# A change to a kernel

A Trainium2 kernel in raw Bass. Each change is traced through the code before it is run; then its result is given, and at the end why.

## The inputs

The reference program's inputs, by name, type and shape:

~~~text
x: float32 [32, 56, 128]
ctx_1024: float32 [32, 1500, 128]
L0_attn_Wq: float32 [128, 128]
L0_attn_Wk: float32 [128, 128]
L0_attn_Wv: float32 [128, 128]
L0_attn_Wa: float32 [128, 16]
L0_attn_Wg: float32 [128, 128]
L0_attn_Wo: float32 [128, 128]
L0_attn_A_log: float32 [16]
L0_attn_dt_bias: float32 [16]
L0_attn_rms_w: float32 [8]
L0_xattn_Wq: float32 [128, 128]
L0_xattn_bq: float32 [128]
L0_xattn_Wk: float32 [128, 128]
L0_xattn_bk: float32 [128]
L0_xattn_Wv: float32 [128, 128]
L0_xattn_bv: float32 [128]
L0_ffn_Wr: float32 [8, 128]
L0_ffn_Wg: float32 [8, 512, 128]
L0_ffn_Wu: float32 [8, 512, 128]
L0_ffn_Wd: float32 [8, 128, 512]
L1_attn_wq: float32 [128, 128]
L1_attn_wk: float32 [128, 128]
L1_attn_wv: float32 [128, 128]
L1_attn_wo: float32 [128, 128]
L1_xattn_Wq: float32 [128, 128]
L1_xattn_bq: float32 [128]
L1_xattn_Wk: float32 [128, 128]
L1_xattn_bk: float32 [128]
L1_xattn_Wv: float32 [128, 128]
L1_xattn_bv: float32 [128]
L1_xattn_Wo: float32 [128, 128]
L1_xattn_bo: float32 [128]
L1_ffn_router_w: float32 [128, 8]
L1_ffn_w1: float32 [8, 128, 512]
L1_ffn_b1: float32 [8, 512]
L1_ffn_w2: float32 [8, 512, 128]
L1_ffn_b2: float32 [8, 128]
L1_ffn_sw1: float32 [128, 512]
L1_ffn_sb1: float32 [512]
L1_ffn_sw2: float32 [512, 128]
L1_ffn_sb2: float32 [128]
~~~

## The kernel

This version passes the check below. Parts that the changes do not touch are left out, as marked.

~~~python
from contextlib import ExitStack
import numpy as np
import concourse.bass as bass
from concourse import mybir
F32 = mybir.dt.float32
F32R = mybir.dt.float32r
ALU = mybir.AluOpType
ACT = mybir.ActivationFunctionType
AX_X = mybir.AxisListType.X
B, L, D = 32, 56, 128
NT = B * L
S = 1500
H, DH = 16, 8
G, HG = 4, 4
# ... lines 15 to 17 left out
ST, SW = 12, S // 12
SB = 500
# ... lines 20 to 75 left out
    def inc(self, instruction):
        instruction.then_inc(self.sem, 1)
    def wait(self, engine, slot, k=None):
        k = self.per if k is None else k
        engine.wait_ge(self.sem, slot * self.per + (self.CREDIT * self.per + k))
def give(engine, *flows):
    for f in flows:
        engine.sem_inc(f.sem, f.CREDIT * f.per)
def rolled(engine, n, slot, lag=None, slot2=None):
# ... lines 85 to 106 left out
def normalize(g, tag):
    nc = g.nc
    with ExitStack() as ctx:
        sem = lambda n: g.semaphore(f"{tag}_{n}")
        sq = ctx.enter_context(nc.sbuf_tensor(f"{tag}_sq", [128, NT], F32))
        sd = ctx.enter_context(nc.sbuf_tensor(f"{tag}_sd", [128, NT], F32))
        mean_done, centred, squared, var_done, logged, rooted, normed = (
            sem(n) for n in ("mean", "centred", "squared", "var", "logged", "rooted", "normed"))
# ... lines 115 to 123 left out
        def _(act):
            for c in range(CH):
                act.wait_ge(centred, c + 1)
                nc.scalar.activation(chunk(sq, c), chunk(g.xn, c), ACT.Square).then_inc(squared, 1)
            for c in range(CH):
                act.wait_ge(var_done, c + 1)
                nc.scalar.activation(chunk(sd, c), g.bank(4 + c)[:, 0:CW], ACT.Ln, bias=g.eps_ln[:, 0:1]).then_inc(logged, 1)
# ... lines 131 to 133 left out
        def _(dve):
            for c in range(CH):
                dve.wait_ge(mean_done, c + 1)
                nc.vector.tensor_tensor(chunk(g.xn, c), chunk(g.xt, c), g.bank(c)[:, 0:CW], ALU.subtract).then_inc(centred, 1)
            for c in range(CH):
                dve.wait_ge(rooted, c + 1)
                nc.vector.tensor_tensor(chunk(g.xn, c), chunk(g.xn, c), chunk(sd, c), ALU.mult).then_inc(normed, 1)
            dve.wait_ge(normed, CH)
# ... lines 142 to 165 left out
def retention(g):
    nc, c_ = g.nc, g.c
    with ExitStack() as ctx:
        sem = lambda n: g.semaphore(f"ret_{n}")
# ... lines 170 to 180 left out
        with nc.Block() as block:
            @block.tensor
            def _(pe):
# ... lines 184 to 187 left out
                for c in range(CH):
# ... lines 189 to 191 left out
                    nc.tensor.matmul(g.bank(1)[:, 0:CW], g.w["Wk"][:], chunk(g.xn, c), start=True, stop=True).then_inc(projected, 1)
# ... lines 193 to 197 left out
            def _(act):
# ... lines 199 to 203 left out
                nc.scalar.activation(t1[:], t1[:], ACT.Ln, bias=1.0).then_inc(s_step, 1)
# ... lines 205 to 208 left out
                nc.scalar.activation(decay[:], t1[:], ACT.Ln, bias=g.eps_alpha[:, 0:1]).then_inc(s_step, 1)
                for c in range(CH):
# ... lines 211 to 214 left out
                    nc.scalar.copy(chunk(xk[:, 0, :], c), chunk(g.xn, c)).then_inc(copied, 1)
# ... lines 216 to 218 left out
            def _(dve):
                dve.wait_ge(a_done, 1)
                z_in = g.bank(7)[:, 0:PAIRS * H].rearrange("p (a h) -> p a h", h=H)
                nc.vector.tensor_tensor(t0[:], z_in, spread(g.w["dt_bias"][:], 1, PAIRS), ALU.add).then_inc(v_step, 1)
                dve.wait_ge(s_step, 4)
                nc.vector.scalar_tensor_tensor(out=t0[:], in0=t0[:], scalar=0.0, in1=t1[:], op0=ALU.max, op1=ALU.add).then_inc(v_step, 1)
# ... lines 225 to 227 left out
                for c in range(CH):
# ... lines 229 to 232 left out
                    nc.vector.reciprocal(r, r).then_inc(inv, 1)
# ... lines 234 to 240 left out
        vs = [sb(f"vs{u}", [128, D]) for u in range(2)]
# ... lines 242 to 245 left out
        parted, spreadq, dmade, v_out, v_copied, d_out, exped, masked, scored, weighed, pved, own, reduced = (
            flow(n) for n in ("parted", "spreadq", "dmade", "v_out", "v_copied", "d_out", "exped", "masked", "scored",
                              "weighed", "pved", "own", "reduced"))
        with nc.Block() as block:
# ... lines 250 to 260 left out
            def _(pe):
                give(pe, v_out, d_out, scored, pved)
                def slot(p, u, h):
                    parted.wait(pe, p)
                    v_copied.wait(pe, p - 1)
# ... lines 266 to 269 left out
                    exped.wait(pe, p - 1)
                    for k in range(2):
                        mm = nc.tensor.matmul(g.ps[:, 2 + k, 0:CW], c_["after"], dm[u][:, 8 * k:8 * k + 8, :], start=True, stop=True)
# ... lines 273 to 280 left out
                def lag(p, u, h):
                    weighed.wait(pe, p)
                    v_copied.wait(pe, p)
                    own.wait(pe, p - 1)
# ... lines 285 to 293 left out
            def _(act):
                give(act, v_copied, exped)
                def slot(p, u, h):
                    v_out.wait(act, p)
# ... lines 298 to 304 left out
            def _(dve):
# ... lines 306 to 312 left out
                def slot2(p, u, h):
                    exped.wait(dve, p)
# ... lines 315 to 320 left out
                def lag(p, u, h):
# ... lines 322 to 325 left out
                    own.wait(dve, p)
# ... lines 327 to 333 left out
        with nc.Block() as block:
            @block.tensor
            def _(pe):
                for c in range(CH):
                    nc.tensor.matmul(g.bank(c)[:, 0:CW], g.w["Wg"][:], chunk(g.xn, c), start=True, stop=True).then_inc(gate_out, 1)
                for c in range(CH):
                    pe.wait_ge(squared2, c + 1)
                    nc.tensor.matmul(g.bank(4 + c)[:, 0:CW], c_["head_mean"], chunk(sq1, c), start=True, stop=True).then_inc(meaned, 1)
# ... lines 342 to 345 left out
            def _(act):
# ... lines 347 to 351 left out
                for c in range(CH):
                    act.wait_ge(meaned, c + 1)
                    nc.scalar.activation(chunk(sq2, c), g.bank(4 + c)[:, 0:CW], ACT.Ln, bias=g.eps_rms[:, 0:1]).then_inc(logged2, 1)
# ... lines 355 to 357 left out
            def _(dve):
# ... lines 359 to 365 left out
                for c in range(CH):
                    dve.wait_ge(projected2, c + 1)
                    nc.vector.tensor_tensor(chunk(g.xt, c), chunk(g.xt, c), g.bank(c)[:, 0:CW], ALU.add).then_inc(added, 1)
                dve.wait_ge(added, CH)
def project_back(g, tag, weight, source, bias=None):
# ... lines 371 to 389 left out
def context_attention(g):
    nc, c_ = g.nc, g.c
    scale = 1.0 / float(np.float32(D) ** 0.5)
    with ExitStack() as ctx:
        sem = lambda n: g.semaphore(f"ctx_{n}")
# ... lines 395 to 398 left out
        q_out, q_done, k_out, k_done = sem("q_out"), sem("q_done"), sem("k_out"), sem("k_done")
        with nc.Block() as block:
            @block.tensor
            def _(pe):
                for c in range(CH):
                    nc.tensor.matmul(g.bank(c)[:, 0:CW], g.w["XWq"][:], chunk(g.xn, c), start=True, stop=True).then_inc(q_out, 1)
# ... lines 405 to 408 left out
            def _(dve):
                for c in range(CH):
                    dve.wait_ge(q_out, c + 1)
                    nc.vector.tensor_scalar(chunk(qq[:, 0, :], c), g.bank(c)[:, 0:CW], g.w["Xbq"][:, 0:1], None, ALU.add).then_inc(q_done, 1)
                dve.wait_ge(q_done, CH)
            @block.scalar
            def _(act):
                for c in range(CH):
                    act.wait_ge(k_out, c + 1)
                    nc.scalar.copy(chunk(qq[:, 1, :], c), g.bank(4 + c)[:, 0:CW]).then_inc(k_done, 1)
                act.wait_ge(k_done, CH)
        cx = [[sb(f"cx{u}{k}", [SW, ST, D]) for k in range(2)] for u in range(2)]
        ct = [sb(f"ct{k}", [128, 3, SB]) for k in range(2)]
# ... lines 422 to 426 left out
        parted, turned, c_copied, scored, peaked, exped, divided, p_turned, p_copied, pved, z_copied = (
            flow(n, k) for n, k in (("parted", 1), ("turned", 6), ("c_copied", 6), ("scored", 1), ("peaked", 3), ("exped", 1),
                                    ("divided", 2), ("p_turned", 3), ("p_copied", 3), ("pved", 1), ("z_copied", 1)))
        with nc.Block() as block:
# ... lines 431 to 440 left out
            def _(pe):
# ... lines 442 to 467 left out
                def slot2(p, u, h):
                    parted.wait(pe, p)
                    c_copied.wait(pe, p)
                    exped.wait(pe, p - 1)
# ... lines 472 to 480 left out
            def _(act):
# ... lines 482 to 487 left out
                def slot2(p, u, h):
                    peaked.wait(act, p)
                    p_turned.wait(act, p - 2)
                    exped.inc(nc.scalar.activation(pr[u][:].rearrange("p (n s) -> p n s", n=3), g.ps[:, 4:7, 0:SB], ACT.Exp,
                                                   bias=small[:, u, 2:3], scale=scale, accum_out=small[:, u, 3:4]))
                rolled(act, PAIRS, slot, None, slot2)
            @block.vector
            def _(dve):
# ... lines 496 to 499 left out
                def lag(p, u, h):
                    exped.wait(dve, p)
# ... lines 502 to 512 left out
                def slot2(p, u, h):
                    scored.wait(dve, p)
                    exped.wait(dve, p - 2)
                    c = g.bank(6)[:, SB + 4:SB + 5]
                    peaked.inc(nc.vector.tensor_reduce(small[:, u, 0:1], g.ps[:, 4:7, 0:SB], mybir.AxisListType.XY, ALU.max))
                    peaked.wait(dve, p, 1)
                    peaked.inc(nc.vector.tensor_tensor(small[:, u, 1:2], small[:, u, 0:1], c, ALU.add))
                    peaked.wait(dve, p, 2)
# ... lines 521 to 524 left out
def choose(g, tag, router, capacity=None):
    nc, c_ = g.nc, g.c
    with ExitStack() as ctx:
        sem = lambda n: g.semaphore(f"{tag}_{n}")
# ... lines 529 to 531 left out
        logits_out, centred, exped, stepped, counted, ready, weights_out, copied, kept = (
            sem(n) for n in ("logits_out", "centred", "exped", "stepped", "counted", "ready", "weights_out", "copied", "kept"))
# ... lines 534 to 536 left out
        with nc.Block() as block:
# ... lines 538 to 553 left out
            def _(act):
                act.wait_ge(centred, 1)
                nc.scalar.activation(sc[:], tmp[:], ACT.Exp).then_inc(exped, 1)
                act.wait_ge(weights_out, 1)
                for k in range(4):
                    n = min(4, TT - 4 * k) * 128
                    nc.scalar.copy(g.ct[:, k * 512:k * 512 + n], g.bank(5 + k if k < 3 else 0)[0:E, 0:n]).then_inc(copied, 1)
                act.wait_ge(copied, 4)
            @block.sync
            def _(sp):
                sp.wait_ge(copied, 4)
                sp.dma_start(g.ct_dram, g.ct[:]).then_inc(kept, 16)
                sp.wait_ge(kept, 16)
            @block.vector
            def _(dve):
# ... lines 569 to 577 left out
                dve.wait_ge(exped, 1)
# ... lines 579 to 620 left out
def experts_relu(g):
    nc, c_ = g.nc, g.c
    UN = CH * FT
    with ExitStack() as ctx:
        sem = lambda n: g.semaphore(f"ffn_{n}")
# ... lines 626 to 636 left out
        with nc.Block() as block:
            @block.sync
            def _(sp):
                def slot(e, u, h):
# ... lines 641 to 643 left out
                    sp.dma_start(wd[u][:].rearrange("p (f d) -> p f d", d=D), g.d["FWdT"][e].rearrange("(f p) d -> p f d", p=128)).then_inc(loaded[u], 16)
# ... lines 645 to 684 left out
            def _(dve):
                nc.vector.memset(zeros[:], 0.0).then_inc(zeroed, 1)
                give(dve, scaled, hidden)
                def slot(e, u, h):
                    dve.wait_ge(loaded[u], 64 * h + 64)
                    up_out.wait(dve, e - 2)
                    for c in range(CH):
                        scaled.inc(nc.vector.tensor_tensor(chunk(xg[u], c), chunk(g.xn, c), chunk(cb[u], c), ALU.mult))
# ... lines 693 to 698 left out
                for c in range(CH):
                    nc.vector.tensor_tensor(chunk(g.xt, c), chunk(g.xt, c), g.bank(c)[:, 0:CW], ALU.add).then_inc(added, 1)
# ... lines 701 to 704 left out
def causal_attention(g):
    nc, c_ = g.nc, g.c
    scale = DH ** -0.5
    with ExitStack() as ctx:
        sem = lambda n: g.semaphore(f"rot_{n}")
# ... lines 710 to 715 left out
        q_out, q_read, half, whole, copied = sem("q_out"), sem("q_read"), sem("half"), sem("whole"), sem("copied")
        sums_begun = sem("sums_begun")
        with nc.Block() as block:
            @block.tensor
            def _(pe):
                n = 0
                for c in range(CH):
                    for plain, swapped in (("RwqT", "RwqS"), ("RwkT", "RwkS")):
                        if n >= 2:
                            pe.wait_ge(whole, n - 1)
                        nc.tensor.matmul(g.bank(2 * (n % 2))[:, 0:CW], g.w[plain][:], chunk(g.xn, c), start=True, stop=True)
                        nc.tensor.matmul(g.bank(2 * (n % 2) + 1)[:, 0:CW], g.w[swapped][:], chunk(g.xn, c), start=True, stop=True).then_inc(q_out, 1)
                        n += 1
            @block.scalar
            def _(act):
                nc.scalar.copy(xq[:, 0, :], g.xn[:]).then_inc(copied, 1)
                act.wait_ge(copied, 1)
            @block.vector
            def _(dve):
                n = 0
                for c in range(CH):
                    for to in (qt, kt[:]):
                        dve.wait_ge(q_out, n + 1)
                        wide = lambda a: a.rearrange("p (b i) -> p b i", i=L)
                        by = lambda name: spread(c_[name], 1, CW // L)
# ... lines 741 to 743 left out
                        nc.vector.tensor_tensor(chunk(to, c), turned[:, 0, :], turned[:, 1, :], ALU.add).then_inc(whole, 1)
# ... lines 745 to 750 left out
        vs = [sb(f"vs{u}", [128, 2, D]) for u in range(2)]
# ... lines 752 to 754 left out
        parted, spreadk, v_out, v_copied, scored, hidden, peaked, centred, exped, summed, divided, p_turned, p_copied, pved, own, reduced = (
            flow(n, k) for n, k in (("parted", 1), ("spreadk", 1), ("v_out", 1), ("v_copied", 1), ("scored", 1), ("hidden", 1), ("peaked", 1),
                                    ("centred", 1), ("exped", 1), ("summed", 2), ("divided", 1), ("p_turned", 1), ("p_copied", 1),
                                    ("pved", 1), ("own", 1), ("reduced", 1)))
        padded = sem("padded")
        with nc.Block() as block:
            @block.gpsimd
            def _(pool):
                give(pool, spreadk)
                def slot(p, u, h):
                    scored.wait(pool, p - 2)
                    for k in range(2):
                        t = nc.gpsimd.tensor_tensor(kb[u][:, k], spread(kt[:, bass.ds(p * (2 * L) + k * L, L)], 1, H),
                                                    spread(c_["head_of"], 2, L), ALU.mult)
# ... lines 769 to 771 left out
            def _(pe):
                give(pe, v_out, scored, p_turned, pved)
                def slot(p, u, h):
                    parted.wait(pe, p)
                    v_copied.wait(pe, p - 1)
                    for k in range(2):
                        for v in range(2):
                            mm = nc.tensor.matmul(g.bank(0)[64 * v:64 * v + L, k * D:k * D + D], part[u][:, 0, k * L:k * L + L], g.w["RwvT"][:],
                                                  start=True, stop=True)
                    v_out.inc(mm)
# ... lines 782 to 788 left out
                def lag(p, u, h):
                    divided.wait(pe, p)
                    p_copied.wait(pe, p - 1)
                    for n in range(H // 2):
                        mm = nc.tensor.transpose(g.bank(2 + n // 4)[:, (n % 4) * 128:(n % 4) * 128 + 128],
                                                 pp[u][:, 2 * n:2 * n + 2, :].rearrange("p h j -> p (h j)"), c_["ident"])
                    p_turned.inc(mm)
                    p_copied.wait(pe, p)
                    v_copied.wait(pe, p)
                    own.wait(pe, p - 1)
                    pe.sem_inc(sums_begun, 1)
                    for k in range(2):
                        for n in range(H // 2):
                            for v in range(2):
                                j = n // 2
                                mm = nc.tensor.matmul(g.bank(6 + v)[32 * j:32 * j + 32, (2 * k + n % 2) * L:(2 * k + n % 2 + 1) * L],
                                                      vs[u][64 * v:64 * v + L, k, 32 * j:32 * j + 32],
# ... lines 806 to 809 left out
            def _(act):
                give(act, v_copied, exped, p_copied)
                def slot(p, u, h):
                    v_out.wait(act, p)
                    pved.wait(act, p - 2)
                    v_copied.inc(nc.scalar.copy(vs[u][:], g.bank(0)[:, 0:2 * D].rearrange("p (k d) -> p k d", k=2)))
                def slot2(p, u, h):
                    centred.wait(act, p)
                    exped.inc(nc.scalar.activation(ss[u][:], ss[u][:], ACT.Exp, scale=scale))
                def lag(p, u, h):
                    p_turned.wait(act, p)
                    pved.wait(act, p - 1)
                    p_copied.inc(nc.scalar.copy(pt[:].rearrange("p (a n) i -> p a (n i)", a=2), g.ps[:, 2:4, :]))
                rolled(act, PAIRS, slot, lag, slot2)
            @block.vector
            def _(dve):
# ... lines 826 to 828 left out
                give(dve, parted, hidden, peaked, centred, summed, divided, own, reduced)
                def slot(p, u, h):
                    scored.wait(dve, p - 2)
                    parted.inc(nc.vector.tensor_copy(part[u][:], xq[:, :, bass.ds(p * (2 * L), 2 * L)]))
                def slot2(p, u, h):
                    scored.wait(dve, p)
                    divided.wait(dve, p - 2)
                    hidden.inc(nc.vector.tensor_tensor(ss[u][:].rearrange("p (n h) i -> p n h i", n=2),
                                                       g.ps[:, 4:6, 0:CW].rearrange("p n (h i) -> p n h i", i=L),
                                                       spread(spread(c_["hide"], 1, 8), 1, 2), ALU.add))
                    hidden.wait(dve, p)
                    peaked.inc(nc.vector.tensor_reduce(st[:, u, 0, :], ss[u][:], AX_X, ALU.max))
                    peaked.wait(dve, p)
                    centred.inc(nc.vector.tensor_tensor(ss[u][:], ss[u][:], spread(st[:, u, 0, :], 2, L), ALU.subtract))
                def lag(p, u, h):
                    exped.wait(dve, p)
                    summed.inc(nc.vector.tensor_reduce(st[:, u, 1, :], ss[u][:], AX_X, ALU.add))
                    summed.wait(dve, p, 1)
                    summed.inc(nc.vector.reciprocal(st[:, u, 2, :], st[:, u, 1, :]))
# ... lines 848 to 852 left out
                    mask = c_["head_in_group"].rearrange("p (n v) -> p v n", v=2)
# ... lines 854 to 856 left out
                    own.inc(t)
                    own.wait(dve, p)
                    reduced.inc(nc.vector.tensor_reduce(ot[:, bass.ds(p * (2 * L), 2 * L)].rearrange("p (k i) -> p k i", k=2),
                                                        om[:].rearrange("p k v n i -> p k i (v n)"), AX_X, ALU.add))
                rolled(dve, PAIRS, slot, lag, slot2)
                reduced.wait(dve, PAIRS - 1)
        project_back(g, "roto", g.w["RwoT"][:], ot[:])
def head_attention(g):
    nc, c_ = g.nc, g.c
    scale = DH ** -0.5
    QW = HG * L
    V9 = DH + 1
    PEAKS = 2 * G * 3
    with ExitStack() as ctx:
        sem = lambda n: g.semaphore(f"hat_{n}")
        flow = lambda n, per=1: Flow(sem(n), per)
        sb = lambda n, s, t=F32: ctx.enter_context(nc.sbuf_tensor(f"hat_{n}", s, t))
        ct = [sb(f"ct{u}", [128, S]) for u in range(2)]
        kf, kl = sb("kf", [128, S]), sb("kl", [128, S], F32R)
        kh = [sb(f"kh{u}", [128, S], F32R) for u in range(2)]
        qn = sb("qn", [128, L], F32R)
        qm = [sb(f"qm{u}", [128, HG, L], F32R) for u in range(2)]
        k3 = [sb(f"k3{u}", [128, G, S], F32R) for u in range(2)]
        q3 = [sb(f"q3{u}", [128, G, QW], F32R) for u in range(2)]
        qf, qs = sb("qf", [96, G, L]), sb("qs", [96, G, L], F32R)
        vs = [sb(f"vs{u}", [SW, ST, H, V9]) for u in range(2)]
        pb = [sb(f"pb{k}", [SW, H * L]) for k in range(3)]
        tops, top = sb("tops", [128, 2 * G, 3]), sb("top", [128, 2 * G])
        om, on, rc = sb("om", [128, 3, L]), sb("on", [128, 2, L]), sb("rc", [128, 2, L])
        ot = sb("ot", [128, 2, NT])
        loaded, placed = ([sem(f"{n}{u}") for u in range(2)] for n in ("loaded", "placed"))
        (n_out, n_copied, n_spread, k_full, v_out, v_copied, q_out, q_split, q_spread, peak_out, peaked, topped, top_out, shifted, k_out, k_high, k_low,
         scored, exped, summed, own, picked, sum_out, inverted, normed) = (flow(n, k) for n, k in (
            ("n_out", 1), ("n_copied", 1), ("n_spread", 1), ("k_full", 3),
            ("v_out", 3), ("v_copied", 3), ("q_out", 1), ("q_split", 3), ("q_spread", 1), ("peak_out", PEAKS), ("peaked", PEAKS),
            ("topped", 1), ("top_out", 1), ("shifted", 1), ("k_out", 3), ("k_high", 3), ("k_low", 3),
# ... lines 893 to 898 stand in the diff
            def _(sp):
                def slot(p, u, h, keys, maxima, sums):
                    if keys:
                        v_out.wait(sp, p - 2)
                        k_out.wait(sp, p - 2)
                        sp.dma_start(ct[u][:], g.d["ctxT"][p]).then_inc(loaded[u], 16)
                    if maxima:
                        q = p - 1
                        k_high.wait(sp, q)
                        k_low.wait(sp, q)
                        scored.wait(sp, q - 2)
                        for n, part in enumerate((kh[1 - u], kl, kh[1 - u])):
                            for j in range(G):
                                sp.dma_start(k3[1 - u][32 * n:32 * n + 32, j, :].bitcast(F32), part[32 * j:32 * j + 32, :].bitcast(F32)).then_inc(placed[1 - u], 16)
                staged(sp, B, slot)
            @block.tensor
# ... lines 915 to 926 stand in the diff
                        picked.wait(pe, q - 1)
                        v_copied.wait(pe, q)
                    for n, w in ((0, 3), (3, 1)):
                        for j in range(G):
                            mm = nc.tensor.matmul(g.bank(PV)[32 * j:32 * j + V9 * w, n * L:(n + w) * L],
                                                  vs[u][:, t, HG * j + n:HG * j + n + w, :].rearrange("p h e -> p (h e)"),
                                                  pb[t % 3][:, (HG * j + n) * L:(HG * j + n + w) * L],
                                                  start=(t == 0 and n == 0), stop=(t == ST - 1), skip_group_check=True)
# ... lines 935 to 949 stand in the diff
                                q_spread.wait(pe, q)
                                shifted.wait(pe, q)
                                pe.wait_ge(placed[u], 12 * 16 * h)
                            exped.wait(pe, *((q, t - 1) if t >= 2 else (q - 1, ST - 1 + t)))
                            for j in range(G):
                                mm = nc.tensor.matmul(g.bank(2 * (t % 2) + j // 2)[0:SW, (j % 2) * QW:(j % 2 + 1) * QW],
                                                      k3[u][:, j, t * SW:(t + 1) * SW], q3[u][:, j, :], start=True, stop=True)
                            scored.inc(mm)
                        if maxima:
                            q = p - 1
# ... lines 960 to 1004 stand in the diff
                        mm = nc.tensor.matmul(g.bank(c)[:, 0:CW], g.w[f"HWo{n}"][:], chunk(ot[:, n, :], c), start=(n == 0), stop=(n == 1))
# ... lines 1006 to 1012 stand in the diff
                            q = p - 2
                            scored.wait(act, q, t + 1)
# ... lines 1015 to 1032 stand in the diff
                staged(act, B, slot)
            @block.gpsimd
            def _(pool):
                give(pool, q_spread, n_spread, k_high, k_low)
                pool.wait_ge(filled, 7)
                def slot(p, u, h, keys, maxima, sums):
                    if maxima:
                        q = p - 1
                        q_split.wait(pool, q, 1)
                        q_split.inc(nc.gpsimd.tensor_copy(qs[:], qf[:]))
                        q_split.wait(pool, q, 2)
                        q_split.inc(nc.gpsimd.tensor_tensor(qs[64:96], qf[64:96], qs[64:96].bitcast(F32), ALU.subtract))
                        q_split.wait(pool, q)
                        scored.wait(pool, q - 2)
                        for j in range(G):
                            t = nc.gpsimd.tensor_tensor(q3[1 - u][0:96, j, :].rearrange("p (h i) -> p h i", h=HG), spread(qs[:, j, :], 1, HG),
                                                        spread(c_["head_in_group"][0:96], 2, L), ALU.mult)
                        q_spread.inc(t)
                    if keys:
                        n_copied.wait(pool, p)
                        peak_out.wait(pool, p - 2)
                        n_spread.inc(nc.gpsimd.tensor_tensor(qm[u][:], spread(qn[:], 1, HG), spread(c_["head_in_group"], 2, L), ALU.mult))
                        if not isinstance(p, int) or p >= 2:
                            pool.wait_ge(placed[u], 12 * 16 * h)
                        if not isinstance(p, int) or p >= 1:
                            pool.wait_ge(placed[1 - u], 12 * 16 * (h + u))
                        for n in range(3):
                            cols = slice(n * SB, (n + 1) * SB)
                            k_full.wait(pool, p, n + 1)
                            k_high.inc(nc.gpsimd.tensor_copy(kh[u][:, cols], kf[:, cols]))
                            k_high.wait(pool, p, n + 1)
                            k_low.inc(nc.gpsimd.tensor_tensor(kl[:, cols], kf[:, cols], kh[u][:, cols].bitcast(F32), ALU.subtract))
                staged(pool, B, slot)
            @block.vector
            def _(dve):
                v = nc.vector
                v.memset(g.bank(PV), 0.0).then_inc(filled, 1)
                for u in range(2):
                    v.memset(k3[u][96:128].bitcast(F32), 1.0).then_inc(filled, 1)
                    v.memset(q3[u][96:128].bitcast(F32), 0.0).then_inc(filled, 1)
                    v.memset(vs[u][:, :, :, DH:V9], 1.0).then_inc(filled, 1)
# ... lines 1074 to 1095 stand in the diff
                        j, r, n = peak_of(m)
                        peaked.inc(v.tensor_reduce(tops[0:2 * L, 2 * j + r, n:n + 1], g.bank(PK + m % 2)[0:2 * L, 0:SB], AX_X, ALU.max))
                    if maxima:
                        q = p - 1
                        peaked.wait(dve, q)
                        top_out.wait(dve, q - 1)
                        topped.inc(v.tensor_reduce(top[0:2 * L, :], tops[0:2 * L], AX_X, ALU.max))
                    if maxima:
                        q = p - 1
                        top_out.wait(dve, q)
                        scored.wait(dve, q - 2)
                        shifted.inc(v.tensor_tensor(q3[1 - u][96:96 + 2 * G].rearrange("p g (c i) -> p (g c) i", c=2),
                                                    spread(g.bank(LAST)[96:96 + 2 * G, 0:2 * L], 1, 2 * G),
                                                    spread(c_["own_chunk"][96:96 + 2 * G], 2, 2 * L), ALU.mult))
                    if sums:
                        q = p - 2
                        summed.wait(dve, q)
                        picked.wait(dve, q - 1)
                        own.inc(v.tensor_tensor(om[:], g.bank(PV)[:, 0:3 * L].rearrange("p (h i) -> p h i", h=3),
                                                spread(c_["head_of_three"], 2, L), ALU.mult))
                        own.wait(dve, q)
                        normed.wait(dve, q - 1)
                        picked.inc(v.tensor_reduce(on[:, 0, :], om[:].rearrange("p h i -> p i h"), AX_X, ALU.add))
                        picked.inc(v.tensor_copy(on[:, 1, :], g.bank(PV)[:, 3 * L:4 * L]))
                staged(dve, B, slot)
                divide(B - 1)
                normed.wait(dve, B - 1)
                for c in range(CH):
                    for n in range(2):
                        t = v.tensor_scalar(chunk(ot[:, n, :], c), chunk(ot[:, n, :], c), g.w["Hbv2"][:, n:n + 1], None, ALU.add)
                    t.then_inc(biased, 1)
                for c in range(CH):
                    dve.wait_ge(projected, c + 1)
                    x = chunk(g.xt, c)
                    v.scalar_tensor_tensor(out=x, in0=g.bank(c)[:, 0:CW], scalar=g.w["Hbo"][:, 0:1], in1=x, op0=ALU.add, op1=ALU.add).then_inc(added, 1)
# ... lines 1131 to 1141 left out
def experts_silu(g):
    nc, c_ = g.nc, g.c
    UN = CH * FT
    N = E + 1
    with ExitStack() as ctx:
        sem = lambda n: g.semaphore(f"moe_{n}")
# ... lines 1148 to 1157 left out
        with nc.Block() as block:
            @block.sync
            def _(sp):
                sp.wait_ge(tenthed, 1)
                sp.dma_start(g.ct9_dram[E:N], tenth[:]).then_inc(kept, 16)
                sp.dma_start(g.ct9_dram[0:E], g.ct[:]).then_inc(kept, 16)
                sp.wait_ge(kept, 32)
                sp.dma_start(cts[:], g.ct9_dram).then_inc(weights_in, 16)
                def slot(e, u, h):
                    down_out.wait(sp, e - 2)
                    sp.dma_start(w1[u][:], g.d["Mw1"][e]).then_inc(loaded[u], 16)
                    sp.dma_start(w2[u][:].rearrange("p (f d) -> p f d", d=D), g.d["Mw2"][e].rearrange("(f p) d -> p f d", p=128)).then_inc(loaded[u], 16)
# ... lines 1170 to 1173 left out
            def _(pe):
                give(pe, up_out, down_out)
# ... lines 1176 to 1183 left out
                def slot(e, u, h):
                    for j in range(UN):
# ... lines 1186 to 1189 left out
                        up_out.inc(nc.tensor.matmul(g.bank(4 + j % 4)[:, 0:CW], w1[u][:, f * 128:f * 128 + 128], chunk(g.xn, c), start=True, stop=True))
                        if j >= 2:
                            down(e, u, j - 2)
                        elif not isinstance(e, int) or e > 0:
# ... lines 1194 to 1198 left out
            def _(act):
                give(act, rectified)
                def slot(e, u, h):
                    act.wait_ge(loaded[u], 64 * h + 64)
                    for j in range(UN):
                        up_out.wait(act, e, j + 1)
                        hidden.wait(act, *((e, j - 3) if j >= 4 else (e - 1, UN - 3 + j)))
                        rectified.inc(nc.scalar.activation(ss[:, j % 4, :], g.bank(4 + j % 4)[:, 0:CW], ACT.Silu, bias=b1[u][:, j % FT:j % FT + 1]))
                rolled(act, N, slot)
            @block.vector
            def _(dve):
                nc.vector.memset(tenth[:], 0.1).then_inc(tenthed, 1)
                give(dve, hidden)
# ... lines 1212 to 1219 left out
                for c in range(CH):
                    nc.vector.tensor_tensor(chunk(g.xt, c), chunk(g.xt, c), g.bank(c)[:, 0:CW], ALU.add).then_inc(added, 1)
# ... lines 1222 to 1225 left out
def padded_heads(a):
    out = np.zeros((2, G, 32, a.shape[1]), a.dtype)
    by_head = a.reshape(G, HG, DH, a.shape[1])
    for i in range(3):
        out[0, :, 9 * i:9 * i + DH] = by_head[:, i]
    out[1, :, 0:DH] = by_head[:, 3]
    return out.reshape(2, 128, a.shape[1])
SMALL = {
# ... lines 1234 to 1240 left out
    "HWq3": ("L1_xattn_Wq", lambda a: np.repeat(a.T.reshape(D, G, 1, 32), 3, axis=2).reshape(D, G * 96)),
    "Hbq3": ("L1_xattn_bq", lambda a: np.tile(a.reshape(G, 32).T, (4, 1))),
    "HWqT": ("L1_xattn_Wq", lambda a: a.T), "Hbq": ("L1_xattn_bq", lambda a: a[:, None]),
    "HWkT": ("L1_xattn_Wk", lambda a: a.T), "Hbk": ("L1_xattn_bk", lambda a: a[:, None]), "HWvT": ("L1_xattn_Wv", lambda a: a.T),
# ... lines 1245 to 1251 left out
def layouts(inputs):
    x = {"xT": inputs["x"].reshape(NT, D).T, "consts": constants()[0], "ctx": inputs["ctx_1024"],
# ... lines 1254 to 1262 left out
def decoder(nc, d, out, upto=99):
    g = Shared()
    g.nc, g.d, g.small = nc, d, list(SMALL) + ["Mb2"]
    with ExitStack() as ctx:
        g.semaphores = []
        sb = lambda n, s, t=F32: ctx.enter_context(nc.sbuf_tensor(n, s, t))
        g.xt, g.xn = sb("xt", [128, NT]), sb("xn", [128, NT])
        _, at = constants()
        g.consts = sb("constants", [128, sum(w for _, w in at.values())])
# ... lines 1272 to 1274 left out
        g.ps = ctx.enter_context(nc.psum_tensor("banks", [128, 8, 512], F32))
        g.bank = lambda k: g.ps[:, k, :]
        g.ct = sb("ct", [E, NT])
# ... lines 1278 to 1283 left out
        for f, *a in (stages[:upto] if isinstance(upto, int) else stages[upto[0]:upto[1]]):
# ... lines 1285 to 1306 left out
~~~

## The check

Each version is built for the chip and then run in the instruction-level simulator with its race detector on. The run must end, and the outputs must be finite and agree with the reference within bounds. A version can fail by a data race, a semaphore race, a deadlock, NaN or inf, wrong values, a read of memory that it has not written, or a refusal by the build. The simulator fills memory that was never written with NaN and refuses most reads of bytes that still belong to an earlier tile.

## Change 1, to the kernel above

~~~diff
--- before.py
+++ after.py
@@ -893,6 +893,10 @@
             ("scored", ST), ("exped", ST), ("summed", ST), ("own", 1), ("picked", 2), ("sum_out", 1), ("inverted", 1), ("normed", 1)))
         projected, filled, added, biased = sem("projected"), sem("filled"), sem("added"), sem("biased")
         MISC, PV, PK, LAST = 7, 6, 4, 5
+        NEXT, SUMS = G * L, G * L + L
+        V_AT, Q_AT, K_AT = 1, 5, 7
+        AT = [2, 3, 3, 3, 2, 1, 2, 3, 3, 2, 0, 0]
+        BEFORE = [sum(AT[:t]) for t in range(ST)]
         peak_of = lambda m: (m % G, (m // G) % 2, m // (2 * G))
         with nc.Block() as block:
             @block.sync
@@ -915,12 +919,11 @@
             def _(pe):
                 give(pe, n_out, v_out, q_out, peak_out, top_out, k_out, scored, summed, sum_out)
                 pe.wait_ge(filled, 7)
-                def sum_weights(q, split):
+                def sum_weights(q):
                     picked.wait(pe, q)
-                    q_split.wait(pe, split, 1)
                     normed.wait(pe, q - 1)
-                    nc.tensor.matmul(g.bank(MISC)[:, 0:L], c_["spread_sum"], on[:, 0, :], start=True, stop=True)
-                    sum_out.inc(nc.tensor.matmul(g.bank(MISC)[:, L:2 * L], c_["spread_sum4"], on[:, 1, :], start=True, stop=True))
+                    nc.tensor.matmul(g.bank(MISC)[:, SUMS:SUMS + L], c_["spread_sum"], on[:, 0, :], start=True, stop=True)
+                    sum_out.inc(nc.tensor.matmul(g.bank(MISC)[:, SUMS + L:SUMS + 2 * L], c_["spread_sum4"], on[:, 1, :], start=True, stop=True))
                 def weigh(q, u, t):
                     exped.wait(pe, q, t + 1)
                     if t == 0:
@@ -935,15 +938,6 @@
                     summed.inc(mm)
                 def slot(p, u, h, keys, maxima, sums):
                     for t in range(ST):
-                        if maxima and t < 3:
-                            if t == 0:
-                                k_full.wait(pe, p - 1)
-                            else:
-                                v_copied.wait(pe, p - 1, t)
-                            for n in range(4):
-                                mm = nc.tensor.matmul(g.bank(MISC)[0:SW, n * D:(n + 1) * D], ct[1 - u][:, (4 * t + n) * SW:(4 * t + n + 1) * SW],
-                                                      g.w["HWvT"][:], start=True, stop=True)
-                            v_out.inc(mm)
                         if sums:
                             q = p - 2
                             if t == 0:
@@ -960,45 +954,55 @@
                             if t == 0:
                                 n_spread.wait(pe, q)
                                 k_high.wait(pe, q)
-                            for m in (2 * t, 2 * t + 1):
+                            for m in range(BEFORE[t], BEFORE[t] + AT[t]):
                                 peaked.wait(pe, *((q, m - 1) if m >= 2 else (q - 1, PEAKS - 1 + m)))
                                 if m == 1:
                                     shifted.wait(pe, q - 1)
                                 j, r, n = peak_of(m)
                                 peak_out.inc(nc.tensor.matmul(g.bank(PK + m % 2)[0:2 * L, 0:SB], qm[1 - u][32 * j:32 * j + 32, 2 * r:2 * r + 2, :],
                                                               kh[1 - u][32 * j:32 * j + 32, n * SB:(n + 1) * SB], start=True, stop=True))
-                        if maxima and t == 3:
-                            v_copied.wait(pe, p - 1, 3)
-                            for j in range(G):
-                                mm = nc.tensor.matmul(g.bank(MISC)[0:96, j * L:(j + 1) * L], g.w["HWq3"][:, 96 * j:96 * j + 96],
-                                                      g.xn[:, bass.ds((p - 1) * L, L)], start=True, stop=True)
-                            q_out.inc(mm)
-                        if t == 4 and sums and (not isinstance(p, int) or p >= 3):
-                            sum_weights(p - 3, p - 1 if maxima else p - 2)
-                        if keys and t == 5:
-                            q_split.wait(pe, p - 1, 1)
-                            normed.wait(pe, p - 3)
-                            k_full.wait(pe, p - 1)
-                            n_out.inc(nc.tensor.matmul(g.bank(MISC)[:, 0:L], g.w["HWqT"][:], g.xn[:, bass.ds(p * L, L)], start=True, stop=True))
-                        if keys and 6 <= t < 9:
-                            n = t - 6
+                        if maxima and 0 <= t - V_AT < 3:
+                            n = t - V_AT
+                            if n == 0:
+                                k_full.wait(pe, p - 1)
+                            else:
+                                v_copied.wait(pe, p - 1, n)
+                            for i in range(4 * n, 4 * n + 4):
+                                mm = nc.tensor.matmul(g.bank(MISC)[0:SW, (i % 4) * D:(i % 4 + 1) * D], ct[1 - u][:, i * SW:(i + 1) * SW],
+                                                      g.w["HWvT"][:], start=True, stop=True)
+                            v_out.inc(mm)
+                        if t == Q_AT:
+                            if maxima:
+                                v_copied.wait(pe, p - 1, 3)
+                                for j in range(G):
+                                    mm = nc.tensor.matmul(g.bank(MISC)[0:96, j * L:(j + 1) * L], g.w["HWq3"][:, 96 * j:96 * j + 96],
+                                                          g.xn[:, bass.ds((p - 1) * L, L)], start=True, stop=True)
+                                q_out.inc(mm)
+                            if keys:
+                                n_out.inc(nc.tensor.matmul(g.bank(MISC)[:, NEXT:NEXT + L], g.w["HWqT"][:], g.xn[:, bass.ds(p * L, L)],
+                                                           start=True, stop=True))
+                            if sums and (not isinstance(p, int) or p >= 3):
+                                sum_weights(p - 3)
+                        if keys and 0 <= t - K_AT < 3:
+                            n = t - K_AT
                             if n == 0:
                                 pe.wait_ge(loaded[u], 16 * h + 16)
+                                q_split.wait(pe, p - 1, 1)
                                 n_copied.wait(pe, p)
+                                normed.wait(pe, p - 3)
                             else:
                                 k_full.wait(pe, p, n)
                             k_out.inc(nc.tensor.matmul(g.bank(MISC)[:, 0:SB], g.w["HWkT"][:], ct[u][:, n * SB:(n + 1) * SB], start=True, stop=True))
+                        if maxima and t == 10:
+                            topped.wait(pe, p - 1)
+                            top_out.inc(nc.tensor.matmul(g.bank(LAST)[96:96 + 2 * G, 0:2 * L], top[0:2 * L, :], c_["minus_ident"][0:2 * L, 0:2 * L],
+                                                         start=True, stop=True))
                         if sums and t >= 1:
                             weigh(p - 2, u, t - 1)
                     if sums:
                         weigh(p - 2, u, ST - 1)
-                    if maxima:
-                        q = p - 1
-                        topped.wait(pe, q)
-                        top_out.inc(nc.tensor.matmul(g.bank(LAST)[96:96 + 2 * G, 0:2 * L], top[0:2 * L, :], c_["minus_ident"][0:2 * L, 0:2 * L],
-                                                     start=True, stop=True))
                 staged(pe, B, slot)
-                sum_weights(B - 1, B - 1)
+                sum_weights(B - 1)
                 pe.wait_ge(biased, CH)
                 for c in range(CH):
                     for n in range(2):
@@ -1006,7 +1010,7 @@
                     mm.then_inc(projected, 1)
             @block.scalar
             def _(act):
-                give(act, n_copied, v_copied, k_full, exped)
+                give(act, v_copied, k_full, exped)
                 def slot(p, u, h, keys, maxima, sums):
                     for t in range(ST):
                         if sums:
@@ -1015,18 +1019,15 @@
                             summed.wait(act, *((q, t - 2) if t >= 3 else (q - 1, ST - 2 + t)))
                             exped.inc(nc.scalar.activation(pb[t % 3][:].rearrange("p (n i) -> p n i", n=2), g.ps[0:SW, 2 * (t % 2):2 * (t % 2) + 2, 0:2 * QW],
                                                            ACT.Exp, scale=scale))
-                        if maxima and t < 3:
-                            v_out.wait(act, p - 1, t + 1)
-                            if t == 0:
+                        if maxima and 0 <= t - V_AT < 3:
+                            n = t - V_AT
+                            v_out.wait(act, p - 1, n + 1)
+                            if n == 0:
                                 summed.wait(act, p - 3)
-                            v_copied.inc(nc.scalar.copy(vs[1 - u][:, 4 * t:4 * t + 4, :, 0:DH],
+                            v_copied.inc(nc.scalar.copy(vs[1 - u][:, 4 * n:4 * n + 4, :, 0:DH],
                                                         g.bank(MISC)[0:SW, :].rearrange("p (t h e) -> p t h e", t=4, e=DH)))
-                        if keys and t == 5:
-                            n_out.wait(act, p)
-                            n_spread.wait(act, p - 1)
-                            n_copied.inc(nc.scalar.activation(qn[:], g.bank(MISC)[:, 0:L], ACT.Identity, bias=g.w["Hbq"][:, 0:1]))
-                        if keys and 6 <= t < 9:
-                            n = t - 6
+                        if keys and 0 <= t - K_AT < 3:
+                            n = t - K_AT
                             k_out.wait(act, p, n + 1)
                             k_low.wait(act, p - 1, n + 1)
                             k_full.inc(nc.scalar.activation(kf[:, n * SB:(n + 1) * SB], g.bank(MISC)[:, 0:SB], ACT.Identity, bias=g.w["Hbk"][:, 0:1]))
@@ -1074,22 +1075,35 @@
                 dve.wait_ge(filled, 7)
                 def divide(q):
                     sum_out.wait(dve, q)
-                    inverted.inc(v.reciprocal(rc[:], g.bank(MISC)[:, 0:2 * L].rearrange("p (n i) -> p n i", n=2)))
+                    inverted.inc(v.reciprocal(rc[:], g.bank(MISC)[:, SUMS:SUMS + 2 * L].rearrange("p (n i) -> p n i", n=2)))
                     inverted.wait(dve, q)
                     normed.inc(v.tensor_tensor(ot[:, :, bass.ds(q * L, L)], on[:], rc[:], ALU.mult))
-                give(dve, q_split, peaked, topped, shifted, own, picked, inverted, normed)
+                give(dve, n_copied, q_split, peaked, topped, shifted, own, picked, inverted, normed)
                 def slot(p, u, h, keys, maxima, sums):
-                    if sums and not maxima:
-                        divide(p - 3)
-                    for m in range(PEAKS if maxima else 0):
-                        if m == 10 and (not isinstance(p, int) or p >= 3):
-                            divide(p - 3)
-                        q = p - 1
-                        if m == 8:
-                            q_out.wait(dve, q)
+                    def from_queries():
+                        older = sums and (not isinstance(p, int) or p >= 3)
+                        if maxima:
+                            q_out.wait(dve, p - 1)
+                        if keys:
+                            n_out.wait(dve, p)
+                        if older:
+                            sum_out.wait(dve, p - 3)
+                        if maxima:
+                            q = p - 1
                             q_spread.wait(dve, q - 1)
                             q_split.inc(v.tensor_tensor(qf[:], g.bank(MISC)[0:96, 0:G * L].rearrange("p (g i) -> p g i", g=G),
                                                         spread(g.w["Hbq3"][0:96, :], 2, L), ALU.add))
+                        if keys:
+                            n_spread.wait(dve, p - 1)
+                            n_copied.inc(v.tensor_scalar(qn[:], g.bank(MISC)[:, NEXT:NEXT + L], g.w["Hbq"][:, 0:1], None, ALU.add))
+                        if older:
+                            divide(p - 3)
+                    if not maxima:
+                        from_queries()
+                    for m in range(PEAKS if maxima else 0):
+                        if m == BEFORE[Q_AT + 1]:
+                            from_queries()
+                        q = p - 1
                         peak_out.wait(dve, q, m + 1)
                         if m == 0:
                             topped.wait(dve, q - 1)
~~~

### Trace

1. The diff, hunk by hunk.
- Constants: `NEXT` = 224, `SUMS` = 280 in bank 7 (`MISC`); `V_AT, Q_AT, K_AT` = 1, 5, 7; `AT` sums to 24 = `PEAKS`; `BEFORE` = 0, 2, 5, 8, 11, 13, 14, 16, 19, 22, 24, 24.
- `sum_weights`: loses `q_split.wait`; writes bank 7 columns 280:336 and 336:392.
- V matmuls at t < 3 are removed with their waits.
- PE slot: peaks by `AT`; V at t = 1..3; Q3, the next query (224:280) and the sums at t = 5; K at t = 7..9; the `top` matmul into bank 5 (`LAST`) at t = 10. The `n_out` matmul loses three waits.
- ACT: no `n_copied`; V copies at t = 1..3, K at t = 7..9.
- DVE: `divide` reads 280:392; `from_queries` runs at m = 14, or first when not `maxima`; it writes `qn` and takes over `n_copied`.

2. Bounds and legality. Bank 7 at t = 5 holds 0:224 (partitions 0:96), 224:280 and 280:392, disjoint and under 512. All use `start=True, stop=True`. The Trainium skill, "PSUM — Partial Sum Buffer", states that `first_mm` clears bits and not data, so earlier results stay readable. The new `tensor_scalar` has one PSUM input and a pointer scalar, the form printed for `Xbq`. Its output `qn` is F32R, and VectorE already writes the F32R `q3` under `shifted.inc`. No SBUF is added.

3. Flow arithmetic. `wait(slot, k)` needs `slot*per + CREDIT*per + k`; `CREDIT` and `staged` are left out. By the indices, `keys` covers p = 0..31, `maxima` p = 1..32 and `sums` p = 2..33. `give` for `n_copied` moves from ACT to DVE, still once, with one increment per `keys` slot. `sum_weights(p - 3)` runs for p = 3..33 (q = 0..30), then `sum_weights(31)`; `divide` runs the same q. At p = 0 `from_queries` does only `qn`; at p = 33 only `divide(30)`. Counts match on both sides.

4. Deadlock within a middle slot, p = 10? DVE reaches `from_queries` at m = `BEFORE[6]` = 14, after 14 `peaked` increments. PE issues peak 13 at t = 5, then Q3, next query and sums, then at t = 6 peaks 14 and 15, which need `peaked` k = 13 and 14: both made before `from_queries`. `sum_weights(7)` needs `picked(7)`, from the end of DVE slot 9, and `normed(6)`, from slot 9. At t = 7 peak 16 needs k = 15, which follows `from_queries`, whose inputs PE already issued. `q_spread(8)` and `n_spread(9)` come from Pool slot 9, whose `k_full(9)` came in slot 9. At t = 10 `topped(9)` needs peaks up to 23, issued at t = 9. DVE then waits for `top_out(9)` before `summed(8)`, in PE's order. No cycle forms.

5. Bank 7, middle slot. V at t = 1 has `k_full.wait(pe, p - 1)`, covering ACT's last K read; t = 2, 3 wait `v_copied` k = 1, 2. Q3 waits `v_copied.wait(pe, p - 1, 3)`, and the two later writers sit behind that wait. DVE waits `q_out`, `n_out` and `sum_out` before any read of the bank, so no matmul of t = 5 is open. K at t = 7 waits `q_split(p - 1, 1)`, `n_copied(p)` and `normed(p - 3)`; `normed` follows `inverted.wait`, so the reciprocal's read is complete. Each reader is waited for.

6. Removed waits of the `n_out` matmul. At p = 0 nothing in this block has touched bank 7. For p = 1..31, V at t = 1 has already waited `k_full(p - 1)`, and K of slot p - 1 waited for the DVE readers. `qn` against Pool: `n_spread.wait(dve, p - 1)` precedes the write, and Pool waits `n_copied(p)`. `qf` keeps `q_spread.wait(dve, q - 1)`.

7. Bank 5 and the moved `top` matmul. It writes partitions 96:104, which odd peaks (0:112) also use. `topped(q)` follows `peaked.wait(dve, q)` at the full count 24, so all reads are done. The next writer, m = 1 at t = 0 of the next slot, keeps `shifted.wait(pe, q - 1)`. `top` is rewritten after `top_out.wait(dve, q - 1)`. Safe on both sides.

8. The tail, p = 32 (`maxima`, `sums`, no `keys`). V waits `k_full(31)`; K(31) waited `normed(28)`. At t = 5 PE writes Q3 for q = 31 and the sums for q = 29. DVE waits `q_out(31)` and `sum_out(29)`, then issues, in order: the `qf` add reading 0:224 (`q_split`), the reciprocal (`inverted`), and after `inverted.wait` the multiply (`normed(29)`). No K follows, so PE executes no `q_split.wait(pe, 31, 1)` in this slot.

9. p = 33: is the `qf` read ordered before `sum_weights(30)` writes bank 7? The old code waited `q_split(31, 1)` here; that line is gone. PE at t = 0 waits `q_spread.wait(pe, q)` with q = p - 2 = 31. Pool increments `q_spread(31)` after `q_split.wait(pool, q, 1)` with q = 31 in its slot 32. So the DVE read is complete, through Pool, before PE passes t = 0. The reciprocal of q = 29 is covered by `normed.wait(pe, q - 1)` = `normed(29)`. ACT's last V copy is covered by `v_copied(31, 3)` from slot 32. The removed wait is implied.

10. The final `sum_weights(31)` waits `picked(31)` and `normed(30)`, which covers the reciprocal of slot 33; `divide(31)` waits `sum_out(31)`. `on` against rewriting: DVE keeps `normed.wait(dve, q - 1)` before `picked`; in slot p that is `normed(p - 3)`, issued earlier in the same slot and after `sum_out(p - 3)`, so PE's read of `on` is over. `rc` is rewritten in `divide(q)` after that wait for `normed(q - 1)` in the previous slot.

11. `ct` and `vs`. V reads `ct[1 - u]` loaded in slot p - 1, where PE waited `loaded`; SP still waits `v_out(p - 2)` and `k_out(p - 2)`. Index i runs 0..11 with bank column `(i % 4) * D`, as before. The first copy keeps `summed.wait(act, p - 3)`. ACT order: Exp t = 1 precedes the copy n = 0, and PE's V at t = 2 comes after its score of t = 2, which needs only `exped` k = 1. `k_low.wait(act, p - 1, n + 1)` is unchanged.

12. Semaphore ambiguity. Each changed flow but `q_split` keeps a single incrementing engine: `n_copied` is now all DVE, credit included. `q_split` is shared by DVE and Pool; DVE's increment follows `q_spread(q - 1)`, which follows Pool's two, as before. The repeated `sum_out.wait` in `divide` asks for a value already met.

13. Weighing. No fault follows from the printed lines. The riskiest new access is the write of `sum_weights(30)` into bank 7 at p = 33 without its `q_split` wait, closed by `q_spread.wait(pe, q)` at t = 0 together with `normed.wait(pe, q - 1)`. Next comes DVE's read of a bank with three writers, closed by the three waits at the head of `from_queries`. A bank race or a build refusal of the F32R write stays a small residual risk. The version is expected to pass.

Verdict before the run: it passes the check (chance of passing: 82 in 100).

### Result

The version passed the check.

## Why change 1 passed

A near version failed with a data race:

~~~text
PsumBankConflict: PSUM bank conflict (core 0): DVE READ(banks) and the earlier PE WRITE(banks) both use PSUM bank 7, partitions 0-31, and nothing orders them: the earlier instruction is PE instruction #2695 and engine DVE is only synchronized with PE instructions through #2694.
Prior Instruction I-4160 :  PE Matmult out=[dt.float32@banks_set+3808:[[4096, 128], [1, 56]]] in=[dt.float32@xn_set+56:[[1792, 128], [1, 56]], dt.float32@w_HWqT_set:[[128, 128], [1, 128]]] start_tensor_calc=True stop_tensor_calc=True tile_size=(128, 128) tile_position=(0, 0)  update:S[hat_n_out]++1
[cut]
~~~

From that version to this one:

~~~diff
--- before.py
+++ after.py
@@ -1082,15 +1082,20 @@
                 def slot(p, u, h, keys, maxima, sums):
                     def from_queries():
+                        older = sums and (not isinstance(p, int) or p >= 3)
+                        if maxima:
+                            q_out.wait(dve, p - 1)
+                        if keys:
+                            n_out.wait(dve, p)
+                        if older:
+                            sum_out.wait(dve, p - 3)
                         if maxima:
                             q = p - 1
-                            q_out.wait(dve, q)
                             q_spread.wait(dve, q - 1)
                             q_split.inc(v.tensor_tensor(qf[:], g.bank(MISC)[0:96, 0:G * L].rearrange("p (g i) -> p g i", g=G),
                                                         spread(g.w["Hbq3"][0:96, :], 2, L), ALU.add))
                         if keys:
-                            n_out.wait(dve, p)
                             n_spread.wait(dve, p - 1)
                             n_copied.inc(v.tensor_scalar(qn[:], g.bank(MISC)[:, NEXT:NEXT + L], g.w["Hbq"][:, 0:1], None, ALU.add))
-                        if sums and (not isinstance(p, int) or p >= 3):
+                        if older:
                             divide(p - 3)
                     if not maxima:
~~~

At t = 5 PE writes bank 7 three times in a row: the `HWq3` matmuls into columns 0:224, the `HWqT` matmul into 224:280, and the sums into 280:392. DVE reads all three ranges. The Trainium skill, "PSUM — Partial Sum Buffer", gives the deciding rule: two engines on one bank × quadrant at once collide, even on disjoint columns.

The version holds because `from_queries` puts `q_out.wait(dve, p - 1)`, `n_out.wait(dve, p)` and `sum_out.wait(dve, p - 3)` ahead of its first read. The next writer, the K matmul at t = 7, waits for `q_split`, `n_copied` and `normed`.

Of these three, the near version waited only on `q_out` before the `qf` add. Its message names I-4160, which updates `hat_n_out`, at offset 3808 = 7 × 512 + 224, that is `NEXT`. Its input is at `xn` offset 56, so p = 1. DVE was synchronized through #2694, and this write is #2695. The printed part of the message does not name the DVE instruction; at p = 1 the only DVE read of bank 7 ahead of `n_out.wait(dve, p)` in the near version is the `qf` add on `[0:96, 0:G * L]`, which shares partitions 0-31 but no column with that write.

The hoisted `sum_out` wait guards the same read for p = 3..32; a version without only that wait is not shown. No run on the chip is shown either.

The trace in hindsight. Step 5 decided it: DVE "waits `q_out`, `n_out` and `sum_out` before any read of the bank", and the near version placed the `n_out` and `sum_out` waits after the `qf` add. Step 13 ranked this access second, behind the write at p = 33; the near run's conflict is on this one. Step 3's slot ranges rested on the left-out `staged`, and steps 8 and 9 build on them. Step 2 closed the F32R write of `qn` by likeness to `q3`. The result settles both doubts of step 13 for the check: the build accepted the write and no bank race was reported.

To carry over. When a change packs several matmul results into different columns of one PSUM bank, and PE does not wait between those matmuls for the reading engine's reads, check that the reading engine waits for the last of those matmuls before its first read of the bank in the same quadrants, not only for the one whose columns it reads.
